# A change to a kernel

A Trainium2 kernel in raw Bass. Each change is traced through the code before it is run; then its result is given, and at the end why.

## The inputs

From the reference program:

~~~python
kernel_name = 'mk_adj_ffn_d1_adj_r2_e0c368'
~~~

The reference program's inputs, by name, type and shape:

~~~text
x: float32 [128, 64, 128]
adj: float32 [64, 64]
L0_gnn_W1: float32 [256, 128]
L0_gnn_b1: float32 [256]
L0_gnn_g1: float32 [256]
L0_gnn_be1: float32 [256]
L0_gnn_W2: float32 [128, 256]
L0_gnn_b2: float32 [128]
L0_gnn_g2: float32 [128]
L0_gnn_be2: float32 [128]
L0_ffn_router_w: float32 [8, 128]
L0_ffn_w1: float32 [8, 341, 128]
L0_ffn_w2: float32 [8, 128, 341]
L0_ffn_w3: float32 [8, 341, 128]
~~~

## The kernel

This version passes the check below. Parts that the changes do not touch are left out, as marked.

~~~python
import concourse.bass as bass
from concourse import mybir
from contextlib import ExitStack
P = 128
B, N, C = 128, 64, 128
TOK = B * N
T = TOK // P
GT = 4
GR = T // GT
GC = GT * P
QT = T // 4
HID = 256
HALVES = HID // P
E, TOPK, HF = 8, 2, 341
EPS = 1e-5
ACT_TILES = 2
CHUNKS = (20, 32, 12)
RING = 8
UNIT = 2
UNITS = RING // UNIT
SLOTS = tuple(-(-(TOPK * nt + E - 1) // RING) * RING for nt in CHUNKS)
NS = sum(SLOTS)
ROW = C + 1
HA = 342
HB = 2 * HF - HA
PAD = 512 - HA
KC = 114
KJ = (KC, KC, HF - 2 * KC)
def build(nc, x, adj, gw1, gw2, gvec, rw, w13, w2, out):
    f32, f32r, i32 = mybir.dt.float32, mybir.dt.float32r, mybir.dt.int32
    ACT, ALU, AX = mybir.ActivationFunctionType, mybir.AluOpType, mybir.AxisListType.X
    ds = bass.ds
    V, S = nc.vector, nc.scalar
    chunk0 = [sum(CHUNKS[:c]) for c in range(len(CHUNKS))]
    slot0 = [sum(SLOTS[:c]) for c in range(len(CHUNKS))]
    NTX, NSX = max(CHUNKS), max(SLOTS)
    G = [t // GT for t in chunk0] + [GR]
    MID = (G[1] + G[2]) // 2
    PARTS = ((0, G[1]), (G[1], MID), (MID, G[2]), (G[2], GR))
    sent = [nc.dram_tensor(f"sent{c}", [s * P, ROW], f32, kind="Internal").ap() for c, s in enumerate(SLOTS)]
    back = [nc.dram_tensor(f"back{c}", [s * P, C], f32, kind="Internal").ap() for c, s in enumerate(SLOTS)]
    with ExitStack() as ctx:
        def sb(name, shape, dt=f32):
            return ctx.enter_context(nc.sbuf_tensor(name, shape, dt))
        def sem(name):
            return ctx.enter_context(nc.semaphore(name))
        xs = sb("xs", [P, T, C])
        big = sb("big", [P, 2 * TOK + T])
        hid = [big[:, h * TOK:(h + 1) * TOK] for h in range(HALVES)]
        gout = hid[0]
        zrow = big[:, TOK:TOK + T * ROW].rearrange("p (t r) -> p t r", r=ROW)
        w13s = sb("w13s", [P, E * 2 * 2 * HF], f32r)
        w2s = sb("w2s", [KC, E * 3 * 2 * C], f32r)
        zTh, zTl = sb("zTh", [P, 2, P], f32r), sb("zTl", [P, 2, P], f32r)
# ... lines 55 to 57 left out
        def part(n):
            at[0] += n
            return arena[:, at[0] - n:at[0]]
# ... lines 61 to 65 left out
        zslot = part(RING * ROW).rearrange("p (s r) -> p s r", r=ROW)
# ... lines 67 to 69 left out
        ysl = part(RING * C).rearrange("p (s c) -> p s c", c=C)
        zTr = part(2 * GC).rearrange("p (b n) -> p b n", b=2)
        at[0] = lists_at
        tmp = [part(E * NTX) for _ in range(5)]
        pair = [part(TOPK * E * NTX), arena[:, lists_at:lists_at + TOPK * E * NTX]]
        so_e, slot_cmp = tmp[4][0:1, 0:NSX], arena[0:1, lists_at:lists_at + 4 * E * NTX]
        ran = part(E * NTX + 1)
        ident, ones = sb("ident", [P, P]), sb("ones", [P, P])
        blk, ahat = sb("blk", [P, P]), sb("ahat", [P, P])
        gw1s, gw2s = sb("gw1s", [P, HID]), sb("gw2s", [P, HALVES, C])
        vec, rws = sb("vec", [P, 9]), sb("rws", [P, E])
        b1, g1, be1 = vec[:, 0:2], vec[:, 2:4], vec[:, 4:6]
        b2, g2, be2 = vec[:, 6:7], vec[:, 7:8], vec[:, 8:9]
        zero = sb("zero", [P, ROW])
        st6 = sb("st6", [P, T, 6])
        hst = sb("hst", [P, HALVES, GR * 6])
        ost = sb("ost", [P, GR * 6])
        mean, rstd, nmr = sb("mean", [P, T]), sb("rstd", [P, T]), sb("nmr", [P, T])
        rv, rs, rt = sb("rv", [P, T]), sb("rs", [P, T]), sb("rt", [P, T])
        mv = sb("mv", [P, HALVES, 2])
# ... lines 90 to 94 left out
        idx = sb("idx", [P, TOPK, T], i32)
# ... lines 96 to 100 left out
        before = sb("before", [P, P])
        ps = ctx.enter_context(nc.psum_tensor("ps", [P, 8, 512], f32))
# ... lines 103 to 110 left out
        psz = ps[:, 4, 0:P]
        psh = ps[0:KC, 5, 0:3 * P]
        psy = [ps[:, b, 0:2 * C] for b in (6, 7)]
        x_in = [sem(f"x_in{q}") for q in range(4)]
        adj_in, par_in = sem("adj_in"), sem("par_in")
        stage13_in, stage2_in = sem("stage13_in"), sem("stage2_in")
        zeroed = sem("zeroed")
        consts, cleared = sem("consts"), sem("cleared")
        split = sem("split")
        stat_ok = sem("stat_ok")
        dseq = sem("dseq")
        root_in, root_out = sem("root_in"), sem("root_out")
        adj_col, adj_sc, adj_T, adj_ok = sem("adj_col"), sem("adj_sc"), sem("adj_T"), sem("adj_ok")
# ... lines 124 to 132 left out
        v2_ok, sel_ok, rank_mm = sem("v2_ok"), sem("sel_ok"), sem("rank_mm")
        routed, etab_ok = sem("routed"), sem("etab_ok")
        sent_k0, sent_k1 = [sem(f"sent_k0_{h}") for h in range(2)], sem("sent_k1")
        regate = sem("regate")
        slot_in = [sem(f"slot_in{u}") for u in range(UNITS)]
        slot_out = [sem(f"slot_out{u}") for u in range(UNITS)]
        zT_mm, zh_ok, zl_ok = sem("zT_mm"), sem("zh_ok"), sem("zl_ok")
        h13_mm, silu_ok, h_ok = sem("h13_mm"), sem("silu_ok"), sem("h_ok")
        hT_mm, hTh_ok, hTl_ok = sem("hT_mm"), sem("hTh_ok"), sem("hTl_ok")
        y_mm, y_lo, y_ev = sem("y_mm"), sem("y_lo"), sem("y_ev")
        got_k0, got_k1 = [sem(f"got_k0_{h}") for h in range(2)], sem("got_k1")
        stored = sem("stored")
        block = ctx.enter_context(nc.Block())
        @block.sync
        def _(sp):
            xv = x.rearrange("(t p) c -> p t c", p=P)
            def load_x(q):
                sp.dma_start(xs[:, q * QT:(q + 1) * QT, :], xv[:, q * QT:(q + 1) * QT, :]).then_inc(x_in[q], 16)
            sp.dma_start(blk[0:N, 0:N], adj).then_inc(adj_in, 16)
            sp.dma_start(blk[N:P, N:P], adj).then_inc(adj_in, 16)
            load_x(0)
            sp.dma_start(gw1s[:, :], gw1).then_inc(par_in, 16)
            sp.dma_start(vec[:, :], gvec).then_inc(par_in, 16)
            for q in range(1, 4):
                load_x(q)
            sp.dma_start(gw2s[:, :, :], gw2.rearrange("(h p) o -> p h o", p=P)).then_inc(par_in, 16)
            sp.dma_start(rws[:, :], rw).then_inc(par_in, 16)
            with sp.Fori(0, E) as e:
                sp.wait_ge(split, e * 4 + 1)
                sp.dma_start(st13, w13[:, ds(e * (2 * HF), 2 * HF)]).then_inc(stage13_in, 16)
                sp.dma_start(st2[0:KC, :].rearrange("p (j c) -> p j c", j=3)[:, 0:2, :],
                             w2[ds(e * HF, 2 * KC), :].rearrange("(j p) c -> p j c", p=KC)).then_inc(stage2_in, 16)
                sp.dma_start(st2[0:KJ[2], 2 * C:3 * C], w2[ds(e * HF + 2 * KC, KJ[2]), :]).then_inc(stage2_in, 16)
            def step(src, u, src_row, dst, dst_row, done):
                if done is not None:
                    sp.wait_ge(y_ev, done)
                if dst is not None:
                    sp.dma_start(dst[ds(dst_row, UNIT * P), :].rearrange("(s p) c -> p s c", p=P),
                                 ysl[:, UNIT * u:UNIT * u + UNIT, :]).then_inc(slot_out[u], 16)
                if src is not None:
                    sp.dma_start(zslot[:, UNIT * u:UNIT * u + UNIT, :],
                                 src[ds(src_row, UNIT * P), :].rearrange("(s p) c -> p s c", p=P)).then_inc(slot_in[u], 16)
            for c in range(len(CHUNKS)):
                sp.wait_ge(sent_k1, 16 * (chunk0[c] + CHUNKS[c]))
                for u in range(UNITS):
                    n = slot0[c] // UNIT + u
                    step(sent[c], u, u * UNIT * P,
                         back[c - 1] if c else None, (SLOTS[c - 1] - RING + u * UNIT) * P if c else None,
                         UNIT * (n - UNITS + 1) if c else None)
                with sp.Fori(1, SLOTS[c] // RING) as r:
                    for u in range(UNITS):
                        step(sent[c], u, r * (RING * P) + u * UNIT * P,
                             back[c], r * (RING * P) + (u * UNIT - RING) * P,
                             r * RING + (slot0[c] + u * UNIT - RING + UNIT))
            for u in range(UNITS):
                step(None, u, None, back[-1], (SLOTS[-1] - RING + u * UNIT) * P, NS - RING + (u + 1) * UNIT)
            ov = out.rearrange("(t p) c -> p t c", p=P)
            for c, nt in enumerate(CHUNKS):
                sp.wait_ge(got_k1, 16 * (chunk0[c] + nt))
                tiles = slice(chunk0[c], chunk0[c] + nt)
                sp.dma_start(ov[:, tiles, :], xs[:, tiles, :]).then_inc(stored, 16)
            sp.wait_ge(stored, 16 * len(CHUNKS))
        @block.gpsimd
        def _(gp):
            gp.memset(blk[0:N, N:P], 0.0).then_inc(cleared, 1)
            gp.memset(blk[N:P, 0:N], 0.0).then_inc(cleared, 1)
            gp.wait_ge(cleared, 2)
            gp.memset(st2, 0.0).then_inc(split, 1)
            gp.memset(zero[:, :], 0.0).then_inc(consts, 1)
            gp.memset(ident[:, :], 0.0).then_inc(consts, 1)
            gp.memset(ones[:, :], 1.0).then_inc(consts, 1)
            gp.iota(revi[:, :], [[-1, E]], base=E, channel_multiplier=0).then_inc(consts, 1)
            gp.iota(soi, [[1, NSX]], base=0, channel_multiplier=0).then_inc(consts, 1)
            gp.wait_ge(consts, 5)
            gp.affine_select(out=ident[:, :], in_=ident[:, :], compare_op=ALU.not_equal, fill=1.0,
                             base=0, pattern=[[-1, P]], channel_multiplier=1).then_inc(consts, 1)
            gp.affine_select(out=before[:, :], in_=zero[:, 0:P], compare_op=ALU.is_gt, fill=-1.0,
                             base=0, pattern=[[1, P]], channel_multiplier=-1).then_inc(consts, 1)
            gp.tensor_copy(rev[:, :], revi[:, :]).then_inc(consts, 1)
            gp.tensor_copy(so[:, :], soi).then_inc(consts, 1)
            with gp.Fori(0, E) as e:
                gp.wait_ge(stage13_in, e * 16 + 16)
                hi, lo = ds(e * (4 * HF), 2 * HF), ds(e * (4 * HF) + 2 * HF, 2 * HF)
# ... lines 216 to 219 left out
                parts = w2s[:, ds(e * (6 * C), 6 * C)].rearrange("p (j b c) -> p j b c", j=3, b=2)
                raw = st2[0:KC, :].rearrange("p (j c) -> p j c", j=3)
                gp.tensor_copy(parts[:, :, 0, :], raw).then_inc(split, 1)
                gp.wait_ge(split, e * 4 + 4)
                gp.tensor_tensor(parts[:, :, 1, :], raw, parts[:, :, 0, :].bitcast(f32), ALU.subtract).then_inc(split, 1)
            for c, s in enumerate(SLOTS):
                gp.dma_start(sent[c].rearrange("(p s) r -> p s r", p=P),
                             zero[:, :].unsqueeze(1).broadcast_to([P, s, ROW])).then_inc(zeroed, 16)
            gp.wait_ge(zeroed, 16 * len(CHUNKS))
            halves = [((t0, t0 + nt // 2), (t0 + nt // 2, t0 + nt)) for t0, nt in zip(chunk0, CHUNKS)]
            done0, got0 = [0, 0], [0, 0]
            for c, nt in enumerate(CHUNKS):
                gp.wait_ge(routed, c + 1)
                for k in range(TOPK):
                    for h, (a, b) in enumerate(halves[c]):
                        if k:
                            gp.wait_ge(sent_k0[h], 16 * done0[h])
                            gp.tensor_copy(zrow[:, a:b, C], gate2[:, a:b]).then_inc(regate, 1)
                            gp.wait_ge(regate, 2 * c + h + 1)
                        else:
                            done0[h] += b - a
                        for t in range(a, b):
                            gp.indirect_dma_start(sent[c], bass.IndirectOffsetOnAxis(idx[:, k, t:t + 1], 0),
                                                  zrow[:, t, :], None).then_inc(sent_k1 if k else sent_k0[h], 16)
            for c, nt in enumerate(CHUNKS):
                for u in range(UNITS):
                    gp.wait_ge(slot_out[u], 16 * ((slot0[c] + SLOTS[c]) // RING))
                for k in range(TOPK):
                    for h, (a, b) in enumerate(halves[c]):
                        if k:
                            gp.wait_ge(got_k0[h], 16 * got0[h])
                        else:
                            got0[h] += b - a
                        for t in range(a, b):
                            gp.indirect_dma_start(xs[:, t, :], None, back[c],
                                                  bass.IndirectOffsetOnAxis(idx[:, k, t:t + 1], 0),
                                                  compute_op=ALU.add).then_inc(got_k1 if k else got_k0[h], 16)
        @block.scalar
        def _(act):
            roots = [0]
            def root(cols):
                roots[0] += 1
                act.wait_ge(root_in, roots[0])
                S.activation(rs[:, cols], rv[:, cols], ACT.Sqrt).then_inc(root_out, 1)
            root(slice(0, 1))
            def ln_tile(g):
                if g >= 2 * QT // GT:
                    act.wait_ge(agg_mm, g - 2 * QT // GT + 1)
                for t in range((g + 1) * GT - ACT_TILES, (g + 1) * GT):
                    ins = S.activation(fring[:, t % (2 * QT), :], xs[:, t, :], ACT.Identity,
                                       bias=nmr[:, t:t + 1], scale=rstd[:, t:t + 1])
                ins.then_inc(f_act, 1)
            def agg_out(g, b, first=False):
                act.wait_ge(agg_mm, g + 1)
                if not first:
                    act.wait_ge(hid_mm, g * 2 - 2)
                S.activation(aggT[:, b, :], psA[b], ACT.Copy).then_inc(agg_ev, 1)
            def hid_out(g, b):
                for h in range(HALVES):
                    act.wait_ge(hid_mm, g * 2 + (h + 1))
                    S.activation(hid[h][:, ds(g * GC, GC)], psH[b][:, h, :], ACT.Identity,
                                 bias=b1[:, h:h + 1]).then_inc(hid_ev, 1)
            G1 = QT // GT
            root(slice(0, QT))
            act.wait_ge(nmr_ok, 1)
            for g in range(G1):
                ln_tile(g)
            act.wait_ge(par_in, 64)
            for g in range(GR):
                if g == G1 - 1:
                    root(slice(QT, T))
                    act.wait_ge(nmr_ok, 2)
                    ln_tile(g + 1)
                    ln_tile(g + 2)
# ... lines 294 to 300 left out
            root(slice(0, 2))
            act.wait_ge(bn1_ok, 1)
            with act.Fori(0, GR) as g:
                for h in range(HALVES):
                    S.activation(hid[h][:, ds(g * GC, GC)], hid[h][:, ds(g * GC, GC)], ACT.Relu,
                                 bias=bnsh[:, h:h + 1], scale=bnsc[:, h:h + 1]).then_inc(relu_ok, 1)
            root(slice(0, 1))
            act.wait_ge(bn2_ok, 1)
            def bn_apply(c):
                for g in range(chunk0[c] // GT, (chunk0[c] + CHUNKS[c]) // GT):
                    a = gout[:, g * GC:(g + 1) * GC]
                    S.activation(a, a, ACT.Identity, bias=bnsh[:, 2:3], scale=bnsc[:, 2:3]).then_inc(bnout, 1)
            def zr_out(g):
                act.wait_ge(zr_mm, g + 1)
                if g >= 2:
                    act.wait_ge(logit_mm, g - 1)
                S.activation(zTr[:, g % 2, :], psZ[g % 2], ACT.Copy).then_inc(zr_ev, 1)
            def scales(c):
                root(slice(chunk0[c], chunk0[c] + CHUNKS[c]))
            def exps(c):
                act.wait_ge(ex_in, c + 1)
                S.activation(tmp[1][:, 0:E * CHUNKS[c]], tmp[0][:, 0:E * CHUNKS[c]], ACT.Exp).then_inc(ex_out, 1)
                act.wait_ge(v2_ok, c + 1)
                S.activation(sm[:, 3, 0:CHUNKS[c]], sm[:, 2, 0:CHUNKS[c]], ACT.Exp).then_inc(ex_out, 1)
            def scales(p):
                root(slice(PARTS[p][0] * GT, PARTS[p][1] * GT))
            def pair_rows(p, exps_of=None):
                g0, g1 = PARTS[p]
                act.wait_ge(nmr_ok, 2 + p + 1)
                for g in range(g0, g1):
                    for t in range(g * GT, (g + 1) * GT - 1):
# ... lines 332 to 350 left out
            exps(2)
            def z_hi(g, i):
                act.wait_ge(zT_mm, g + 1)
                S.activation(zTh[:, i % 2, :], psz, ACT.Copy).then_inc(zh_ok, 1)
            def silu(g, i):
                act.wait_ge(h13_mm, g + 1)
                S.activation(sil[:, i % 2, :], ps13[i % 2][:, 0:HF], ACT.Silu).then_inc(silu_ok, 1)
            def hT_hi(g, i):
                act.wait_ge(hT_mm, g + 1)
                S.activation(hTh[:, i % 2, :], psh, ACT.Copy).then_inc(hTh_ok, 1)
            def y_low(g, i, used):
                act.wait_ge(y_mm, g + 1)
                if used is not None and i % UNIT == 0:
                    act.wait_ge(slot_out[i // UNIT], used)
                S.activation(ysl[:, i, :], psy[i % 2][:, C:2 * C], ACT.Copy, scale=zslot[:, i, C:ROW]).then_inc(y_lo, 1)
            z_hi(0, 0)
            for g in range(2 * RING):
                z_hi(g + 1, g + 1)
                silu(g, g)
                if g >= 1:
                    hT_hi(g - 1, g - 1)
                if g >= 2:
                    y_low(g - 2, (g - 2) % RING, 16 if g - 2 >= RING else None)
            with act.Fori(2, NS // RING - 1) as r:
                for i in range(RING):
                    g = r * RING + i
                    z_hi(g + 1, i + 1)
                    silu(g, i)
                    hT_hi(g - 1, i - 1)
                    y_low(g - 2, (i - 2) % RING, r * 16 if i >= 2 else r * 16 - 16)
            for i in range(RING + 2):
                g = NS - RING + i
                if i < RING - 1:
                    z_hi(g + 1, i + 1)
                if i < RING:
                    silu(g, i)
                if i < RING + 1:
                    hT_hi(g - 1, i - 1)
                y_low(g - 2, (i - 2) % RING, 16 * ((g - 2) // RING))
        @block.vector
        def _(dve):
            seq, roots, seen = [0], [0], [0]
            def link(ins):
                seq[0] += 1
                ins.then_inc(dseq, 1)
                dve.wait_ge(dseq, seq[0])
            def stats(groups):
                seen[0] += groups
                dve.wait_ge(stat_ok, seen[0])
            def rsqrt(dst, cols):
                roots[0] += 1
                a = rv[:, cols]
                dve.wait_ge(root_out, roots[0])
                link(V.reciprocal(dst, rs[:, cols]))
                link(V.tensor_tensor(rt[:, cols], dst, dst, ALU.mult))
                link(V.tensor_tensor(rt[:, cols], rt[:, cols], a, ALU.mult))
                link(V.tensor_scalar(rt[:, cols], rt[:, cols], -0.5, 1.5, ALU.mult, ALU.add))
                link(V.tensor_tensor(dst, dst, rt[:, cols], ALU.mult))
            dve.wait_ge(consts, 9)
            dve.wait_ge(cleared, 2)
            dve.wait_ge(adj_in, 32)
            link(V.tensor_tensor(blk[:, :], blk[:, :], ident[:, :], ALU.add))
            V.tensor_reduce(deg[:, 0:1], blk[:, :], AX, ALU.add).then_inc(adj_sc, 1)
            link(V.tensor_tensor(ahat[:, :], blk[:, :], ident[:, :], ALU.mult))
            link(V.tensor_reduce(deg[:, 1:2], ahat[:, :], AX, ALU.add))
            link(V.tensor_tensor(deg[:, 2:3], deg[:, 0:1], deg[:, 1:2], ALU.subtract))
            dve.wait_ge(adj_col, 1)
            V.tensor_tensor(rv[:, 0:1], psA[0][:, 0:1], deg[:, 2:3], ALU.add).then_inc(root_in, 1)
            rsqrt(deg[:, 3:4], slice(0, 1))
            V.tensor_scalar(blk[:, :], blk[:, :], deg[:, 3:4], None, ALU.mult).then_inc(adj_sc, 1)
            dve.wait_ge(adj_T, 1)
            V.tensor_scalar(ahat[:, :], psA[1][:, 0:P], deg[:, 3:4], None, ALU.mult).then_inc(adj_ok, 1)
            def ln_stats(t0, n):
                cols = slice(t0, t0 + n)
                s = st6[:, cols, :]
                link(V.tensor_tensor(rs[:, cols], s[:, :, 1], s[:, :, 4], ALU.subtract))
                link(V.tensor_tensor(rt[:, cols], rs[:, cols], rs[:, cols], ALU.mult))
                link(V.tensor_tensor(mean[:, cols], s[:, :, 1], s[:, :, 4], ALU.add))
                link(V.tensor_scalar(mean[:, cols], mean[:, cols], 0.5, None, ALU.mult))
                link(V.tensor_tensor(rv[:, cols], s[:, :, 2], s[:, :, 5], ALU.add))
                link(V.tensor_scalar(rv[:, cols], rv[:, cols], 1.0 / C, EPS, ALU.mult, ALU.add))
                V.scalar_tensor_tensor(rv[:, cols], rt[:, cols], 0.25, rv[:, cols], ALU.mult, ALU.add).then_inc(root_in, 1)
            def ln_scales(t0, n):
                cols = slice(t0, t0 + n)
                ln_stats(t0, n)
                rsqrt(rstd[:, cols], cols)
                V.scalar_tensor_tensor(nmr[:, cols], mean[:, cols], -1.0, rstd[:, cols], ALU.mult, ALU.mult).then_inc(nmr_ok, 1)
            def x_stats(q):
                dve.wait_ge(x_in[q], 16)
                for t in range(q * QT, (q + 1) * QT):
                    ins = V.bn_stats(st6[:, t, :], xs[:, t, :])
                ins.then_inc(stat_ok, 1)
            def ln_group(g):
                if g >= 2 * QT // GT:
                    dve.wait_ge(agg_mm, g - 2 * QT // GT + 1)
                for t in range(g * GT, (g + 1) * GT - ACT_TILES):
                    ins = V.tensor_scalar(fring[:, t % (2 * QT), :], xs[:, t, :],
                                          mean[:, t:t + 1], rstd[:, t:t + 1], ALU.subtract, ALU.mult)
                ins.then_inc(f_ready, 1)
            def hid_stats(g):
                for h in range(HALVES):
                    dve.wait_ge(hid_ev, g * 2 + h + 1)
                    ins = V.bn_stats(hst[:, h, g * 6:(g + 1) * 6], hid[h][:, g * GC:(g + 1) * GC])
                ins.then_inc(stat_ok, 1)
# ... lines 455 to 469 left out
            def bn_finish(n, gamma, beta, at, done):
                V.tensor_scalar(rv[:, 0:n], mv[:, 0:n, 1], EPS, None, ALU.add).then_inc(root_in, 1)
                rsqrt(rstd[:, 0:n], slice(0, n))
                link(V.tensor_tensor(bnsc[:, at:at + n], rstd[:, 0:n], gamma, ALU.mult))
                link(V.tensor_tensor(rt[:, 0:n], mv[:, 0:n, 0], bnsc[:, at:at + n], ALU.mult))
                V.tensor_tensor(bnsh[:, at:at + n], beta, rt[:, 0:n], ALU.subtract).then_inc(done, 1)
# ... lines 476 to 478 left out
            def gout_out(g, b):
                dve.wait_ge(out_mm, g + 1)
                a = gout[:, ds(g * GC, GC)]
                V.tensor_scalar(a, psA[b], b2, None, ALU.add).then_inc(out_ev, 1)
                dve.wait_ge(out_ev, g + 1)
                V.bn_stats(ost[:, ds(g * 6, 6)], a).then_inc(stat_ok, 1)
# ... lines 485 to 490 left out
            def residuals(p):
                g0, g1 = PARTS[p]
                for g in range(g0, g1):
                    dve.wait_ge(outT_mm, g + 1)
                    a = xs[:, g * GT:(g + 1) * GT, :].rearrange("p t c -> p (t c)")
                    V.tensor_tensor(a, psT[g % 3], a, ALU.add).then_inc(x2_ok, 1)
                    if g > g0:
                        row_stats(g - 1)
                row_stats(g1 - 1).then_inc(stat_ok, 1)
                stats(1)
            def row_stats(g):
                dve.wait_ge(x2_ok, g + 1)
                for t in range(g * GT, (g + 1) * GT):
                    ins = V.bn_stats(st6[:, t, :], xs[:, t, :])
                return ins
            def route(c):
# ... lines 507 to 519 left out
                V.tensor_tensor(et(d), lg.rearrange("p t e -> p e t"), over_e(mx), ALU.subtract).then_inc(ex_in, 1)
                dve.wait_ge(ex_in, c + 1)
                link(V.scalar_tensor_tensor(et(key), et(d), 0.0, over_t(rev[:, :]), ALU.is_equal, ALU.mult))
                link(V.tensor_reduce(k1, te(key), AX, ALU.max))
                link(V.tensor_tensor(et(m1), over_t(rev[:, :]), over_e(k1), ALU.is_equal))
                link(V.scalar_tensor_tensor(pf, m1, -1e30, d, ALU.mult, ALU.add))
                V.tensor_reduce(v2, te(pf), AX, ALU.max).then_inc(v2_ok, 1)
                dve.wait_ge(v2_ok, c + 1)
                link(V.tensor_tensor(et(key), et(pf), over_e(v2), ALU.is_equal))
                link(V.tensor_tensor(et(key), et(key), over_t(rev[:, :]), ALU.mult))
                link(V.tensor_reduce(k1, te(key), AX, ALU.max))
                link(V.tensor_tensor(et(m2), over_t(rev[:, :]), over_e(k1), ALU.is_equal))
                V.tensor_tensor(both, m1, m2, ALU.add).then_inc(sel_ok, 1)
                dve.wait_ge(ex_out, 2 * c + 2)
                link(V.tensor_reduce(s, te(ex), AX, ALU.add))
                link(V.scalar_tensor_tensor(den, s, 1e-9, e2, ALU.mult, ALU.add))
# ... lines 536 to 541 left out
                starts = ran[:, 0:n].rearrange("p (e t) -> p e t", t=nt)[:, :, 0]
                dve.wait_ge(rank_mm, c + 1)
                link(V.tensor_tensor_scan(ran[:, 1:n + 1], ones[:, 0:1].broadcast_to([P, n]), tot, 0.0, ALU.mult, ALU.add))
                link(V.tensor_tensor(cn, ends, starts, ALU.subtract))
# ... lines 546 to 552 left out
                with nc.allow_low_precision(reason="places are whole numbers below 2**24"):
# ... lines 554 to 556 left out
                    V.tensor_reduce(idx[:, :, t0:t0 + nt], places.rearrange("p k (e t) -> p k t e", t=nt),
                                    AX, ALU.add).then_inc(routed, 1)
                dve.wait_ge(routed, c + 1)
                cmp = slot_cmp[:, 0:E * ns].rearrange("p (s e) -> p s e", e=E)
                link(V.tensor_tensor(cmp, so[0:1, 0:ns].unsqueeze(2).broadcast_to([1, ns, E]),
                                     cum[0:1, :].unsqueeze(1).broadcast_to([1, ns, E]), ALU.is_ge))
                link(V.tensor_reduce(so_e[:, 0:ns], cmp, AX, ALU.add))
                V.tensor_scalar(etab[0:1, slot0[c]:slot0[c] + ns], so_e[:, 0:ns], float(E - 1), None, ALU.min).then_inc(etab_ok, 1)
            link(V.memset(ran[:, 0:1], 0.0))
            def pair_rows(p):
                g0, g1 = PARTS[p]
                residuals(p)
                ln_scales(g0 * GT, (g1 - g0) * GT)
                for t in range(g0 * GT + GT - 1, g1 * GT, GT):
                    V.tensor_scalar(zrow[:, t, 0:C], xs[:, t, :], mean[:, t:t + 1], rstd[:, t:t + 1],
                                    ALU.subtract, ALU.mult).then_inc(z_dve, 1)
# ... lines 573 to 578 left out
            route(2)
            dve.wait_ge(etab_ok, len(CHUNKS))
            link(V.memset(hsl[:, :, HF:3 * KC], 0.0))
            def z_lo(g, i):
                dve.wait_ge(zh_ok, g + 1)
                V.tensor_tensor(zTl[:, i % 2, :], psz, zTh[:, i % 2, :].bitcast(f32), ALU.subtract).then_inc(zl_ok, 1)
            def gated(g, i):
                dve.wait_ge(silu_ok, g + 1)
                V.tensor_tensor(hsl[:, i % 2, 0:HF], ps13[i % 2][:, HF:2 * HF], sil[:, i % 2, :], ALU.mult).then_inc(h_ok, 1)
            def hT_lo(g, i):
                dve.wait_ge(hTh_ok, g + 1)
                V.tensor_tensor(hTl[:, i % 2, :], psh, hTh[:, i % 2, :].bitcast(f32), ALU.subtract).then_inc(hTl_ok, 1)
            def y_out(g, i):
                dve.wait_ge(y_lo, g + 1)
                V.scalar_tensor_tensor(ysl[:, i, :], psy[i % 2][:, 0:C], zslot[:, i, C:ROW], ysl[:, i, :],
                                       ALU.mult, ALU.add).then_inc(y_ev, 1)
            z_lo(0, 0)
            for g in range(RING):
                z_lo(g + 1, g + 1)
                gated(g, g)
                if g >= 1:
# ... lines 600 to 612 left out
                    z_lo(g + 1, i + 1)
                if i < RING:
                    gated(g, i)
                if i < RING + 1:
                    hT_lo(g - 1, i - 1)
                y_out(g - 2, (i - 2) % RING)
        @block.tensor
        def _(pe):
            mm = nc.tensor.matmul
            dve_sc = [0]
            pe.wait_ge(adj_sc, 1)
            mm(psA[0][:, 0:1], blk[:, :], ones[:, 0:1], start=True, stop=True).then_inc(adj_col, 1)
            pe.wait_ge(adj_sc, 2)
            nc.tensor.transpose(psA[1][:, 0:P], blk[:, :], ident[:, :]).then_inc(adj_T, 1)
            pe.wait_ge(adj_ok, 1)
            pe.wait_ge(par_in, 64)
            def agg(g, b, ring, first=False):
                pe.wait_ge(f_ready, g + 1)
                pe.wait_ge(f_act, g + 1)
                if not first:
                    pe.wait_ge(agg_ev, g - 1)
                for u in range(GT):
                    ins = mm(psA[b][:, u * P:(u + 1) * P], fring[:, ring + u, :], ahat[:, :], start=True, stop=True)
                ins.then_inc(agg_mm, 1)
            def hidden(g, b, first=False):
                pe.wait_ge(agg_ev, g + 1)
                if not first:
                    pe.wait_ge(hid_ev, g * 2 - 2)
                for h in range(HALVES):
                    mm(psH[b][:, h, :], gw1s[:, h * P:(h + 1) * P], aggT[:, b, :], start=True, stop=True).then_inc(hid_mm, 1)
            agg(0, 0, 0, True)
            for g in range(GR):
# ... lines 645 to 647 left out
            def graph_out(g, b):
                pe.wait_ge(out_ev, g - 1)
                for h in range(HALVES):
                    pe.wait_ge(relu_ok, g * 2 + (h + 1))
                    ins = mm(psA[b], gw2s[:, h, :], hid[h][:, ds(g * GC, GC)], start=(h == 0), stop=(h == HALVES - 1))
                ins.then_inc(out_mm, 1)
# ... lines 654 to 658 left out
            with pe.Fori(1, GR // 2) as j:
                graph_out(j * 2, 0)
                graph_out(j * 2 + 1, 1)
            def back_to_rows(*groups):
                for g in range(*groups):
                    pe.wait_ge(bnout, g + 1)
                    if g >= 3:
                        pe.wait_ge(x2_ok, g - 2)
                    for u in range(GT):
                        ins = nc.tensor.transpose(psT[g % 3][:, u * P:(u + 1) * P],
                                                  gout[:, g * GC + u * P:g * GC + (u + 1) * P], ident[:, :])
                    ins.then_inc(outT_mm, 1)
            def z_cols(g, b, first=False):
                pe.wait_ge(z_ok, g + 1)
                pe.wait_ge(z_dve, g + 1)
                if not first:
                    pe.wait_ge(zr_ev, g - 1)
                for u in range(GT):
                    ins = nc.tensor.transpose(psZ[b][:, u * P:(u + 1) * P], zrow[:, g * GT + u, 0:C], ident[:, :])
                ins.then_inc(zr_mm, 1)
            def logits(g, b, c):
                pe.wait_ge(zr_ev, g + 1)
                for u in range(GT):
                    ins = mm(psL[c % 2][:, ds((g * GT + (u - chunk0[c])) * E, E)], zTr[:, b, u * P:(u + 1) * P],
                             rws[:, :], start=True, stop=True)
                ins.then_inc(logit_mm, 1)
            def ranks(c):
                n = E * CHUNKS[c]
                pe.wait_ge(sel_ok, c + 1)
                if c:
                    pe.wait_ge(routed, c)
                mm(psR[:, 0:n], before[:, :], tmp[3][:, 0:n], start=True, stop=True)
                mm(psR[:, n:2 * n], ones[:, :], tmp[3][:, 0:n], start=True, stop=True).then_inc(rank_mm, 1)
            def columns(p, c, rows=None, ranks_of=None):
                g0, g1 = PARTS[p]
# ... lines 694 to 714 left out
            def zT(g, i, turn, first=False):
                if not first:
                    pe.wait_ge(zl_ok, g)
                if i % UNIT == 0:
                    pe.wait_ge(slot_in[i // UNIT], turn)
                nc.tensor.transpose(psz, zslot[:, i, 0:C], ident[:, :]).then_inc(zT_mm, 1)
            def w13_at(e, part, c0, n):
                return w13s[:, ds(e * (4 * HF) + (part * 2 * HF + c0), n)]
            def w2_at(e, j, k):
                return w2s[0:k, ds(e * (6 * C) + j * 2 * C, 2 * C)]
            def h13(g, i, e):
                b = i % 2
                cols = ((ps13[b][:, 0:HA], 0, HA), (ps13[b][:, HA:2 * HF], HA, HB))
                for z, part, st, sp_ in ((zTh, 0, True, False), (zTh, 1, False, False), (zTl, 0, False, True)):
                    for o, c0, n in cols:
                        ins = mm(o, z[:, b, :], w13_at(e, part, c0, n), start=st, stop=sp_)
                ins.then_inc(h13_mm, 1)
            def hT(g, i, first=False):
                pe.wait_ge(h_ok, g + 1)
                if not first:
                    pe.wait_ge(hTl_ok, g)
                for j in range(3):
                    ins = nc.tensor.transpose(psh[:, j * P:(j + 1) * P], hsl[:, i % 2, j * KC:(j + 1) * KC], ident[:, :])
                ins.then_inc(hT_mm, 1)
            def y(g, i, e, first=False):
                if not first:
                    pe.wait_ge(y_ev, g - 1)
                for j, k in enumerate(KJ):
                    for h in (hTh, hTl):
                        ins = mm(psy[i % 2], h[0:k, i % 2, j * P:(j + 1) * P], w2_at(e, j, k),
                                 start=(j == 0 and h is hTh), stop=(j == 2 and h is hTl))
                ins.then_inc(y_mm, 1)
            def experts(g, n):
                return nc.values_load_multi_w_load_instructions(
                    etab[0:1, ds(g, n)], engines=(mybir.EngineType.PE,), min_val=0, max_val=E - 1,
                    skip_runtime_bounds_check_because="the table is clamped to E - 1 and counts from 0")[1]
            def addresses(e, e2):
                if e is not None:
                    for part in range(2):
                        for c0, n in ((0, HA), (HA, HB)):
                            pe.lower_ap(w13_at(e, part, c0, n))
                if e2 is not None:
                    for j, k in enumerate(KJ):
                        pe.lower_ap(w2_at(e2, j, k))
# ... lines 759 to 768 left out
            HR = RING // 2
# ... lines 770 to 800 left out
def kernel(x, adj, L0_gnn_W1, L0_gnn_b1, L0_gnn_g1, L0_gnn_be1, L0_gnn_W2, L0_gnn_b2, L0_gnn_g2, L0_gnn_be2,
# ... lines 802 to 822 left out
    args = [nc.dram_tensor(k, v.shape, mybir.dt.from_np(v.dtype), kind="ExternalInput").ap() for k, v in arrays.items()]
    out = nc.dram_tensor("out_rows", (TOK, C), mybir.dt.float32, kind="ExternalOutput").ap()
# ... lines 825 to 828 left out
~~~

## The check

Each version is built for the chip and then run in the instruction-level simulator with its race detector on. The run must end, and the outputs must be finite and agree with the reference within bounds. A version can fail by a data race, a semaphore race, a deadlock, NaN or inf, wrong values, a read of memory that it has not written, or a refusal by the build. The simulator fills memory that was never written with NaN and refuses most reads of bytes that still belong to an earlier tile.

## Change 1, to the kernel above

~~~diff
--- before.py
+++ after.py
@@ -20,7 +20,7 @@
 UNITS = RING // UNIT
 SLOTS = tuple(-(-(TOPK * nt + E - 1) // RING) * RING for nt in CHUNKS)
 NS = sum(SLOTS)
-ROW = C + 1
+ROW = C + 2
 HA = 342
 HB = 2 * HF - HA
 PAD = 512 - HA
@@ -38,14 +38,16 @@
     MID = (G[1] + G[2]) // 2
     PARTS = ((0, G[1]), (G[1], MID), (MID, G[2]), (G[2], GR))
     sent = [nc.dram_tensor(f"sent{c}", [s * P, ROW], f32, kind="Internal").ap() for c, s in enumerate(SLOTS)]
-    back = [nc.dram_tensor(f"back{c}", [s * P, C], f32, kind="Internal").ap() for c, s in enumerate(SLOTS)]
+    back = nc.dram_tensor("back", [SLOTS[0] * P, C], f32, kind="Internal").ap()
+    home = [None] + [nc.dram_tensor(f"home{c}", [(TOPK * CHUNKS[c] + 1) * P, C], f32, kind="Internal").ap()
+                     for c in range(1, len(CHUNKS))]
     with ExitStack() as ctx:
         def sb(name, shape, dt=f32):
             return ctx.enter_context(nc.sbuf_tensor(name, shape, dt))
         def sem(name):
             return ctx.enter_context(nc.semaphore(name))
         xs = sb("xs", [P, T, C])
-        big = sb("big", [P, 2 * TOK + T])
+        big = sb("big", [P, 2 * TOK + 2 * T])
         hid = [big[:, h * TOK:(h + 1) * TOK] for h in range(HALVES)]
         gout = hid[0]
         zrow = big[:, TOK:TOK + T * ROW].rearrange("p (t r) -> p t r", r=ROW)
@@ -74,13 +76,16 @@
         pair = [part(TOPK * E * NTX), arena[:, lists_at:lists_at + TOPK * E * NTX]]
         so_e, slot_cmp = tmp[4][0:1, 0:NSX], arena[0:1, lists_at:lists_at + 4 * E * NTX]
         ran = part(E * NTX + 1)
+        def home_of(g):
+            return big[:, (g - G[1]) * GT * TOPK * C:(g - G[1] + 1) * GT * TOPK * C].rearrange(
+                "p (t k c) -> p t k c", k=TOPK, c=C)
         ident, ones = sb("ident", [P, P]), sb("ones", [P, P])
         blk, ahat = sb("blk", [P, P]), sb("ahat", [P, P])
         gw1s, gw2s = sb("gw1s", [P, HID]), sb("gw2s", [P, HALVES, C])
         vec, rws = sb("vec", [P, 9]), sb("rws", [P, E])
         b1, g1, be1 = vec[:, 0:2], vec[:, 2:4], vec[:, 4:6]
         b2, g2, be2 = vec[:, 6:7], vec[:, 7:8], vec[:, 8:9]
-        zero = sb("zero", [P, ROW])
+        blank = sb("blank", [P, ROW])
         st6 = sb("st6", [P, T, 6])
         hst = sb("hst", [P, HALVES, GR * 6])
         ost = sb("ost", [P, GR * 6])
@@ -114,7 +119,7 @@
         x_in = [sem(f"x_in{q}") for q in range(4)]
         adj_in, par_in = sem("adj_in"), sem("par_in")
         stage13_in, stage2_in = sem("stage13_in"), sem("stage2_in")
-        zeroed = sem("zeroed")
+        zeroed, blanked = sem("zeroed"), sem("blanked")
         consts, cleared = sem("consts"), sem("cleared")
         split = sem("split")
         stat_ok = sem("stat_ok")
@@ -136,11 +141,14 @@
         regate = sem("regate")
         slot_in = [sem(f"slot_in{u}") for u in range(UNITS)]
         slot_out = [sem(f"slot_out{u}") for u in range(UNITS)]
+        slot_home = [sem(f"slot_home{u}") for u in range(UNITS)]
         zT_mm, zh_ok, zl_ok = sem("zT_mm"), sem("zh_ok"), sem("zl_ok")
         h13_mm, silu_ok, h_ok = sem("h13_mm"), sem("silu_ok"), sem("h_ok")
         hT_mm, hTh_ok, hTl_ok = sem("hT_mm"), sem("hTh_ok"), sem("hTl_ok")
         y_mm, y_lo, y_ev = sem("y_mm"), sem("y_lo"), sem("y_ev")
         got_k0, got_k1 = [sem(f"got_k0_{h}") for h in range(2)], sem("got_k1")
+        dest_ok, home_in = sem("dest_ok"), sem("home_in")
+        summed, added, last_in = sem("summed"), sem("added"), sem("last_in")
         stored = sem("stored")
         block = ctx.enter_context(nc.Block())
         @block.sync
@@ -163,42 +171,65 @@
                 sp.dma_start(st2[0:KC, :].rearrange("p (j c) -> p j c", j=3)[:, 0:2, :],
                              w2[ds(e * HF, 2 * KC), :].rearrange("(j p) c -> p j c", p=KC)).then_inc(stage2_in, 16)
                 sp.dma_start(st2[0:KJ[2], 2 * C:3 * C], w2[ds(e * HF + 2 * KC, KJ[2]), :]).then_inc(stage2_in, 16)
-            def step(src, u, src_row, dst, dst_row, done):
-                if done is not None:
-                    sp.wait_ge(y_ev, done)
-                if dst is not None:
-                    sp.dma_start(dst[ds(dst_row, UNIT * P), :].rearrange("(s p) c -> p s c", p=P),
-                                 ysl[:, UNIT * u:UNIT * u + UNIT, :]).then_inc(slot_out[u], 16)
-                if src is not None:
-                    sp.dma_start(zslot[:, UNIT * u:UNIT * u + UNIT, :],
-                                 src[ds(src_row, UNIT * P), :].rearrange("(s p) c -> p s c", p=P)).then_inc(slot_in[u], 16)
-            for c in range(len(CHUNKS)):
+            def load(c, u, row):
+                sp.dma_start(zslot[:, UNIT * u:UNIT * u + UNIT, :],
+                             sent[c][ds(row, UNIT * P), :].rearrange("(s p) r -> p s r", p=P)).then_inc(slot_in[u], 16)
+            def store_back(u, row, done):
+                sp.wait_ge(y_ev, done)
+                sp.dma_start(back[ds(row, UNIT * P), :].rearrange("(s p) c -> p s c", p=P),
+                             ysl[:, UNIT * u:UNIT * u + UNIT, :]).then_inc(slot_out[u], 16)
+            def rows_sent(c):
                 sp.wait_ge(sent_k1, 16 * (chunk0[c] + CHUNKS[c]))
+            RP = RING * P
+            rows_sent(0)
+            for u in range(UNITS):
+                load(0, u, u * UNIT * P)
+            with sp.Fori(1, SLOTS[0] // RING) as r:
                 for u in range(UNITS):
-                    n = slot0[c] // UNIT + u
-                    step(sent[c], u, u * UNIT * P,
-                         back[c - 1] if c else None, (SLOTS[c - 1] - RING + u * UNIT) * P if c else None,
-                         UNIT * (n - UNITS + 1) if c else None)
-                with sp.Fori(1, SLOTS[c] // RING) as r:
-                    for u in range(UNITS):
-                        step(sent[c], u, r * (RING * P) + u * UNIT * P,
-                             back[c], r * (RING * P) + (u * UNIT - RING) * P,
-                             r * RING + (slot0[c] + u * UNIT - RING + UNIT))
+                    store_back(u, r * RP + (u * UNIT - RING) * P, r * RING + (u * UNIT + UNIT - RING))
+                    load(0, u, r * RP + u * UNIT * P)
+            rows_sent(1)
             for u in range(UNITS):
-                step(None, u, None, back[-1], (SLOTS[-1] - RING + u * UNIT) * P, NS - RING + (u + 1) * UNIT)
+                store_back(u, (SLOTS[0] - RING + u * UNIT) * P, SLOTS[0] - RING + u * UNIT + UNIT)
+                load(1, u, u * UNIT * P)
+            with sp.Fori(1, SLOTS[1] // RING) as r:
+                for u in range(UNITS):
+                    sp.wait_ge(slot_home[u], r * 32)
+                    load(1, u, r * RP + u * UNIT * P)
+            rows_sent(2)
             ov = out.rearrange("(t p) c -> p t c", p=P)
-            for c, nt in enumerate(CHUNKS):
-                sp.wait_ge(got_k1, 16 * (chunk0[c] + nt))
-                tiles = slice(chunk0[c], chunk0[c] + nt)
-                sp.dma_start(ov[:, tiles, :], xs[:, tiles, :]).then_inc(stored, 16)
-            sp.wait_ge(stored, 16 * len(CHUNKS))
+            def store(g, groups=1):
+                sp.dma_start(ov[:, g * GT:(g + groups) * GT, :], xs[:, g * GT:(g + groups) * GT, :]).then_inc(stored, 16)
+            def load_home(g, c, done):
+                rows = home[c][(g - G[c]) * GT * TOPK * P:(g + 1 - G[c]) * GT * TOPK * P, :]
+                sp.dma_start(home_of(g), rows.rearrange("(t p k) c -> p t k c", p=P, k=TOPK)).then_inc(done, 16)
+            for r in range(SLOTS[2] // RING):
+                for u in range(UNITS):
+                    sp.wait_ge(slot_home[u], 32 * (SLOTS[1] // RING + r))
+                    load(2, u, r * RP + u * UNIT * P)
+                    n = r * UNITS + u - UNITS
+                    if 0 <= n < G[2] - G[1]:
+                        load_home(G[1] + n, 1, home_in)
+            sp.wait_ge(got_k1, 16 * CHUNKS[0])
+            store(0, G[1])
+            for g in range(G[1], G[2]):
+                sp.wait_ge(added, g - G[1] + 1)
+                store(g)
+            for u in range(UNITS):
+                sp.wait_ge(slot_home[u], 32 * ((NS - SLOTS[0]) // RING))
+            for g in range(G[2], GR):
+                load_home(g, 2, last_in)
+            for g in range(G[2], GR):
+                sp.wait_ge(added, g - G[1] + 1)
+                store(g)
+            sp.wait_ge(stored, 16 * (1 + GR - G[1]))
         @block.gpsimd
         def _(gp):
             gp.memset(blk[0:N, N:P], 0.0).then_inc(cleared, 1)
             gp.memset(blk[N:P, 0:N], 0.0).then_inc(cleared, 1)
             gp.wait_ge(cleared, 2)
             gp.memset(st2, 0.0).then_inc(split, 1)
-            gp.memset(zero[:, :], 0.0).then_inc(consts, 1)
+            gp.memset(blank[:, :], 0.0).then_inc(consts, 1)
             gp.memset(ident[:, :], 0.0).then_inc(consts, 1)
             gp.memset(ones[:, :], 1.0).then_inc(consts, 1)
             gp.iota(revi[:, :], [[-1, E]], base=E, channel_multiplier=0).then_inc(consts, 1)
@@ -206,7 +237,7 @@
             gp.wait_ge(consts, 5)
             gp.affine_select(out=ident[:, :], in_=ident[:, :], compare_op=ALU.not_equal, fill=1.0,
                              base=0, pattern=[[-1, P]], channel_multiplier=1).then_inc(consts, 1)
-            gp.affine_select(out=before[:, :], in_=zero[:, 0:P], compare_op=ALU.is_gt, fill=-1.0,
+            gp.affine_select(out=before[:, :], in_=blank[:, 0:P], compare_op=ALU.is_gt, fill=-1.0,
                              base=0, pattern=[[1, P]], channel_multiplier=-1).then_inc(consts, 1)
             gp.tensor_copy(rev[:, :], revi[:, :]).then_inc(consts, 1)
             gp.tensor_copy(so[:, :], soi).then_inc(consts, 1)
@@ -223,8 +254,12 @@
                 gp.wait_ge(split, e * 4 + 4)
                 gp.tensor_tensor(parts[:, :, 1, :], raw, parts[:, :, 0, :].bitcast(f32), ALU.subtract).then_inc(split, 1)
             for c, s in enumerate(SLOTS):
-                gp.dma_start(sent[c].rearrange("(p s) r -> p s r", p=P),
-                             zero[:, :].unsqueeze(1).broadcast_to([P, s, ROW])).then_inc(zeroed, 16)
+                gp.wait_ge(zeroed, 16 * c)
+                gp.iota(blank[:, C + 1:ROW].bitcast(i32), [[0, 1]], base=TOPK * CHUNKS[c] * P,
+                        channel_multiplier=1).then_inc(blanked, 1)
+                gp.wait_ge(blanked, c + 1)
+                gp.dma_start(sent[c].rearrange("(s p) r -> p s r", p=P),
+                             blank[:, :].unsqueeze(1).broadcast_to([P, s, ROW])).then_inc(zeroed, 16)
             gp.wait_ge(zeroed, 16 * len(CHUNKS))
             halves = [((t0, t0 + nt // 2), (t0 + nt // 2, t0 + nt)) for t0, nt in zip(chunk0, CHUNKS)]
             done0, got0 = [0, 0], [0, 0]
@@ -235,25 +270,45 @@
                         if k:
                             gp.wait_ge(sent_k0[h], 16 * done0[h])
                             gp.tensor_copy(zrow[:, a:b, C], gate2[:, a:b]).then_inc(regate, 1)
-                            gp.wait_ge(regate, 2 * c + h + 1)
                         else:
                             done0[h] += b - a
+                        gp.iota(zrow[:, a:b, C + 1].bitcast(i32), [[TOPK * P, b - a]],
+                                base=(a - chunk0[c]) * TOPK * P + k, channel_multiplier=TOPK).then_inc(dest_ok, 1)
+                        if k:
+                            gp.wait_ge(regate, 2 * c + h + 1)
+                        gp.wait_ge(dest_ok, 4 * c + 2 * k + h + 1)
                         for t in range(a, b):
                             gp.indirect_dma_start(sent[c], bass.IndirectOffsetOnAxis(idx[:, k, t:t + 1], 0),
                                                   zrow[:, t, :], None).then_inc(sent_k1 if k else sent_k0[h], 16)
-            for c, nt in enumerate(CHUNKS):
-                for u in range(UNITS):
-                    gp.wait_ge(slot_out[u], 16 * ((slot0[c] + SLOTS[c]) // RING))
-                for k in range(TOPK):
-                    for h, (a, b) in enumerate(halves[c]):
-                        if k:
-                            gp.wait_ge(got_k0[h], 16 * got0[h])
-                        else:
-                            got0[h] += b - a
-                        for t in range(a, b):
-                            gp.indirect_dma_start(xs[:, t, :], None, back[c],
-                                                  bass.IndirectOffsetOnAxis(idx[:, k, t:t + 1], 0),
-                                                  compute_op=ALU.add).then_inc(got_k1 if k else got_k0[h], 16)
+            gathers = [(k, h, t) for k in range(TOPK) for h, (a, b) in enumerate(halves[0]) for t in range(a, b)]
+            def scatter(i, c, y_count):
+                gp.wait_ge(y_ev, y_count)
+                gp.indirect_dma_start(home[c], bass.IndirectOffsetOnAxis(zslot[:, i, C + 1:ROW].bitcast(i32), 0),
+                                      ysl[:, i, :], None, bounds_check=TOPK * CHUNKS[c] * P - 1,
+                                      oob_is_err=False).then_inc(slot_home[i // UNIT], 16)
+            for n in range(SLOTS[1]):
+                if n == RING:
+                    for u in range(UNITS):
+                        gp.wait_ge(slot_out[u], 16 * (SLOTS[0] // RING))
+                scatter(n % RING, 1, slot0[1] + n + 1)
+                if RING <= n < RING + len(gathers):
+                    k, h, t = gathers[n - RING]
+                    if k and t == halves[0][h][0]:
+                        gp.wait_ge(got_k0[h], 16 * (halves[0][h][1] - halves[0][h][0]))
+                    gp.indirect_dma_start(xs[:, t, :], None, back, bass.IndirectOffsetOnAxis(idx[:, k, t:t + 1], 0),
+                                          compute_op=ALU.add).then_inc(got_k1 if k else got_k0[h], 16)
+            for n in range(SLOTS[2]):
+                scatter(n % RING, 2, slot0[2] + n + 1)
+                if n >= RING and n - RING < 2 * (G[2] - G[1]):
+                    g, step = G[1] + (n - RING) // 2, (n - RING) % 2
+                    y = home_of(g)
+                    if step == 0:
+                        gp.wait_ge(home_in, 16 * (g - G[1] + 1))
+                        gp.tensor_tensor(y[:, :, 0, :], y[:, :, 0, :], y[:, :, 1, :], ALU.add).then_inc(summed, 1)
+                    else:
+                        gp.wait_ge(summed, g - G[1] + 1)
+                        a = xs[:, g * GT:(g + 1) * GT, :]
+                        gp.tensor_tensor(a, a, y[:, :, 0, :], ALU.add).then_inc(added, 1)
         @block.scalar
         def _(act):
             roots = [0]
@@ -358,26 +413,33 @@
             def hT_hi(g, i):
                 act.wait_ge(hT_mm, g + 1)
                 S.activation(hTh[:, i % 2, :], psh, ACT.Copy).then_inc(hTh_ok, 1)
-            def y_low(g, i, used):
+            R0 = SLOTS[0] // RING
+            def y_low(g, i, turn, by_pool=False):
                 act.wait_ge(y_mm, g + 1)
-                if used is not None and i % UNIT == 0:
-                    act.wait_ge(slot_out[i // UNIT], used)
-                S.activation(ysl[:, i, :], psy[i % 2][:, C:2 * C], ACT.Copy, scale=zslot[:, i, C:ROW]).then_inc(y_lo, 1)
-            z_hi(0, 0)
-            for g in range(2 * RING):
-                z_hi(g + 1, g + 1)
-                silu(g, g)
-                if g >= 1:
-                    hT_hi(g - 1, g - 1)
-                if g >= 2:
-                    y_low(g - 2, (g - 2) % RING, 16 if g - 2 >= RING else None)
-            with act.Fori(2, NS // RING - 1) as r:
+                if i % UNIT == 0 and by_pool:
+                    act.wait_ge(slot_home[i // UNIT], turn * 32 - R0 * 32)
+                elif i % UNIT == 0 and not (isinstance(turn, int) and turn == 0):
+                    act.wait_ge(slot_out[i // UNIT], turn * 16)
+                S.activation(ysl[:, i, :], psy[i % 2][:, C:2 * C], ACT.Copy, scale=zslot[:, i, C:C + 1]).then_inc(y_lo, 1)
+            def turn(r, old=False, new=False):
                 for i in range(RING):
                     g = r * RING + i
                     z_hi(g + 1, i + 1)
                     silu(g, i)
-                    hT_hi(g - 1, i - 1)
-                    y_low(g - 2, (i - 2) % RING, r * 16 if i >= 2 else r * 16 - 16)
+                    if i or not (isinstance(r, int) and r == 0):
+                        hT_hi(g - 1, i - 1)
+                    if i >= 2:
+                        y_low(g - 2, i - 2, r, new)
+                    elif not (isinstance(r, int) and r == 0):
+                        y_low(g - 2, i + RING - 2, r - 1, old)
+            z_hi(0, 0)
+            turn(0)
+            turn(1)
+            with act.Fori(2, R0 + 1) as r:
+                turn(r)
+            turn(R0 + 1, old=False, new=True)
+            with act.Fori(R0 + 2, NS // RING - 1) as r:
+                turn(r, old=True, new=True)
             for i in range(RING + 2):
                 g = NS - RING + i
                 if i < RING - 1:
@@ -386,7 +448,7 @@
                     silu(g, i)
                 if i < RING + 1:
                     hT_hi(g - 1, i - 1)
-                y_low(g - 2, (i - 2) % RING, 16 * ((g - 2) // RING))
+                y_low(g - 2, (i - 2) % RING, (g - 2) // RING, True)
         @block.vector
         def _(dve):
             seq, roots, seen = [0], [0], [0]
@@ -590,7 +652,7 @@
                 V.tensor_tensor(hTl[:, i % 2, :], psh, hTh[:, i % 2, :].bitcast(f32), ALU.subtract).then_inc(hTl_ok, 1)
             def y_out(g, i):
                 dve.wait_ge(y_lo, g + 1)
-                V.scalar_tensor_tensor(ysl[:, i, :], psy[i % 2][:, 0:C], zslot[:, i, C:ROW], ysl[:, i, :],
+                V.scalar_tensor_tensor(ysl[:, i, :], psy[i % 2][:, 0:C], zslot[:, i, C:C + 1], ysl[:, i, :],
                                        ALU.mult, ALU.add).then_inc(y_ev, 1)
             z_lo(0, 0)
             for g in range(RING):
@@ -616,6 +678,13 @@
                 if i < RING + 1:
                     hT_lo(g - 1, i - 1)
                 y_out(g - 2, (i - 2) % RING)
+            dve.wait_ge(added, G[2] - G[1])
+            for g in range(G[2], GR):
+                y = home_of(g)
+                dve.wait_ge(last_in, 16 * (g - G[2] + 1))
+                link(V.tensor_tensor(y[:, :, 0, :], y[:, :, 0, :], y[:, :, 1, :], ALU.add))
+                a = xs[:, g * GT:(g + 1) * GT, :]
+                V.tensor_tensor(a, a, y[:, :, 0, :], ALU.add).then_inc(added, 1)
         @block.tensor
         def _(pe):
             mm = nc.tensor.matmul
~~~

### Trace

1. Hunks in order.
   - `ROW = C + 2`: rows of `sent`, `zrow`, `zslot` and the blank row become 130 wide. Column 129 is an index.
   - `back` shrinks to chunk 0; `home[1]`, `home[2]` are new DRAM buffers; `big` grows by T columns; `home_of(g)` views `big`; `zero` becomes `blank`.
   - New semaphores: `blanked`, `slot_home[u]`, `dest_ok`, `home_in`, `summed`, `added`, `last_in`.
   - Sync queue: `step` is split into `load` and `store_back`; `load_home` and stores per group are added.
   - Pool: iotas for pads and destinations, scatters to `home`, chunk 0 gathers interleaved, chunk 1 sums.
   - Scalar: `y_low` waits on `slot_out` or `slot_home`. Vector: gate slice, chunk 2 sums.

2. Constants. SLOTS: 47 rounds up to 48, 71 to 72, 31 to 32, so NS = 152. Turns are 6, 9, 4, and 19 in all. G = [0, 5, 13, 16].

3. Does column 129 hold the right number? `base=(a - chunk0[c]) * TOPK * P + k, channel_multiplier=TOPK` with step 256 gives (t - chunk0)·256 + 2p + k, matching `"(t p k) c -> p t k c"`. For k = 1 the overwrite follows `gp.wait_ge(sent_k0[h], 16 * done0[h])`, so the k = 0 reads are over, and `dest_ok` is waited at 4c+2k+h+1 before the scatters. Pads carry 256·CHUNKS[c] + p, beyond `bounds_check=TOPK * CHUNKS[c] * P - 1`, so they are dropped. Each blank iota follows the earlier fill (`zeroed` at 16c) and precedes its own (`blanked`).

4. Does `home_of` overlap live data? Groups 5..12 take columns 0..8191, which is `gout`; groups 13..15 take 8192..11263, over `zrow` tiles 0..23. The loads come after `rows_sent(2)`, so those rows were sent and the transposes that read `gout` precede chunk 2's routing. `zrow` ends at 8192 + 64·130 = 16512, the new width of `big`. The gate write in `route` and the arena total are partly left out, and nothing is inferred from them.

5. Are the `ysl` reuse waits right? For `turn(0)` no wait; `turn(1)` has i < 2 on turn 0 with no wait and i >= 2 on `slot_out` 16. The loop reaches r = 6, waiting for 96, and `slot_out[u]` ends at 6·16 = 96. `turn(7, old=False, new=True)` waits 96 for i < 2 and `slot_home` 32 after that. The dynamic loop runs 8..17, and the tail uses turns 17 and 18, up to 384. Two scatters per unit and turn give 32, so these counts agree.

6. Does `zslot` reuse hold? `load(1, u)` on trip r waits `slot_home[u]` at 32r; the scatter itself waited `y_ev`, behind every other reader of that slot. Chunk 2 turn r waits 32(9 + r). The scatters of a next turn need that load first, so every such wait is for a complete total.

7. Can it deadlock? `y_low` of slot s follows `z_hi` of s + 3. Reloading unit 3 needs slots 6 and 7, which need slot 10, in unit 1 of the next turn, loaded earlier. Pool at chunk 2, n = 8, waits `home_in` 16; sync issues that load at r = 1, u = 0 after scatters 0 and 1. For m = 4 the load needs scatters 8 and 9, and Pool waits at n = 16. For m = 7 it needs 14 and 15, with Pool at 22. No cycle appears. The gathers occupy n = 8..47 of 72.

8. Is `home` complete before it is read? At r = 0 sync waits all four `slot_home[u]` at 288, the whole of chunk 1, before the first `load_home` at r = 1. Chunk 2 waits 32·13 = 416 on all four. Every token fills both k rows, so no unwritten row is read.

9. What do the intermediate `home_in` waits prove? Sync at r = 1 issues `load_home(5, 1, home_in)`, waits `slot_home[1]` at 320, issues a `load` and then `load_home(6, 1, home_in)`. That `slot_home` wait concerns scatters 2 and 3 and says nothing of load 5 having landed. Loads 5 to 7 can therefore be in flight together, all adding to `home_in`. Pool waits `gp.wait_ge(home_in, 16 * (g - G[1] + 1))`, that is 16 first. The Trainium skill's DMA page says a transfer increments once for each of up to 16 engines that finish independently, and that two transfers in flight on one semaphore let a wait for the first pass on the second's increments. So the count of 16 alone does not show that `home_of(5)` has landed.

10. Could queue order save it? Both come from the sync queue, with 128 partitions outermost, so all 16 engines take part. The same page says completion is not FIFO per issuing engine: engine 0 may post for load 6 while engine 15 has not posted for load 5. Queue order alone does not close this.

11. The end is plainer:
    `for g in range(G[2], GR): load_home(g, 2, last_in)` issues three loads back to back with no wait between. Vector waits `16 * (g - G[2] + 1)`, so 16, 32, 48. At 16 and 32 the increments of any of the three can meet the wait. Only 48 is a full total.

12. Are the unchanged waits of that kind too? `x_in` has one semaphore per quarter, loaded back to back, and `par_in` is waited only at 64. `sent_k1` is waited at 320 with later sends to come, but chunk 1's k = 1 sends follow a full `sent_k0[h]` wait on transfers behind chunk 0's on all 16 SWDGE engines, whose increments are strongly ordered. No such gate stands between the `last_in` loads.

13. The rest, briefly. `summed` orders the two Pool adds. Vector adds to `added` only after it reached 8. `got_k0[h]` at 160 and `got_k1` at 320 are full totals. `stored` ends at 16·12 = 192, with 1 + 8 + 3 stores. The Pool operands are SBUF tensors, and none touches PSUM.

14. Weighing. Data layout, counts and slot cycles hold. The fault is several HWDGE loads sharing `last_in`, certain to overlap in issue, with waits at partial sums; the waits on `home_in` are met first. The forecast is a semaphore race. The doubt is whether the detector treats transfers of one sync queue as completing in order.

Verdict before the run: it fails with a semaphore race (chance of passing: 27 in 100).

### Result

The version failed with a semaphore race.

~~~text
SemaphoreRace: DVE (I-3179) waits for semaphore $184 last_in >= 16, which can be met by SP (I-290) (incremented it to 16) and also by SP (I-292) (incremented it to 48): on hardware the wait may pass after either.
~~~

## Trying a fix

Step 11 found this fault: DVE (I-3179) is the first `last_in` wait, for 16; SP (I-290) and SP (I-292), which brought the count to 16 and 48, are loads of the back-to-back trio. Step 9 names the same sharing of `home_in`, changed here too.

~~~diff
--- before.py
+++ after.py
@@ -148,6 +148,6 @@
         y_mm, y_lo, y_ev = sem("y_mm"), sem("y_lo"), sem("y_ev")
         got_k0, got_k1 = [sem(f"got_k0_{h}") for h in range(2)], sem("got_k1")
-        dest_ok, home_in = sem("dest_ok"), sem("home_in")
-        summed, added, last_in = sem("summed"), sem("added"), sem("last_in")
+        dest_ok, home_in = sem("dest_ok"), [sem(f"home_in{n}") for n in range(G[2] - G[1])]
+        summed, added, last_in = sem("summed"), sem("added"), [sem(f"last_in{n}") for n in range(GR - G[2])]
         stored = sem("stored")
         block = ctx.enter_context(nc.Block())
@@ -210,5 +210,5 @@
                     n = r * UNITS + u - UNITS
                     if 0 <= n < G[2] - G[1]:
-                        load_home(G[1] + n, 1, home_in)
+                        load_home(G[1] + n, 1, home_in[n])
             sp.wait_ge(got_k1, 16 * CHUNKS[0])
             store(0, G[1])
@@ -219,5 +219,5 @@
                 sp.wait_ge(slot_home[u], 32 * ((NS - SLOTS[0]) // RING))
             for g in range(G[2], GR):
-                load_home(g, 2, last_in)
+                load_home(g, 2, last_in[g - G[2]])
             for g in range(G[2], GR):
                 sp.wait_ge(added, g - G[1] + 1)
@@ -304,5 +304,5 @@
                     y = home_of(g)
                     if step == 0:
-                        gp.wait_ge(home_in, 16 * (g - G[1] + 1))
+                        gp.wait_ge(home_in[g - G[1]], 16)
                         gp.tensor_tensor(y[:, :, 0, :], y[:, :, 0, :], y[:, :, 1, :], ALU.add).then_inc(summed, 1)
                     else:
@@ -682,5 +682,5 @@
             for g in range(G[2], GR):
                 y = home_of(g)
-                dve.wait_ge(last_in, 16 * (g - G[2] + 1))
+                dve.wait_ge(last_in[g - G[2]], 16)
                 link(V.tensor_tensor(y[:, :, 0, :], y[:, :, 0, :], y[:, :, 1, :], ALU.add))
                 a = xs[:, g * GT:(g + 1) * GT, :]
~~~

Each of the eight `home_in` and three `last_in` loads gets its own semaphore, so every wait for 16 is a full total that only its own load can meet. The list sizes 13 - 5 and 16 - 13 match the indices. Nine more semaphores are needed; the message's $184 suggests that they fit within 256. Issue order is untouched, so no new deadlock is expected. A later fault hidden by this one remains the main risk. Chance of passing: 84 in 100.

The patched version passed the check.

The run confirms that a semaphore for each load closes the reported race, and that nine more semaphores fit; it was not run on a chip. The patch cures the fault: each wait for 16 is now met by its own load alone. It adds no order between loads and gives up no overlap or part of the change, only nine semaphores. Both lists were patched together, so the run does not prove that `home_in` needed it.

## Why change 1 failed

A wait for a count is safe from an increment that it did not count if that increment is ordered after the wait, or after the increments that it counted. The third load of the closing loop is ordered after neither, and nothing else shows Vector that the first has landed. The Trainium skill's DMA page gives the ground: engines count one by one, and completion is not FIFO per issuing engine.

These loads are new. Before the change the rows came back by Pool gathers, each half's second pass behind a full total on `got_k0[h]`.

A chip is open to the same harm. Vector could add `home_of(13)` rows that have not landed, and the page reports stale partitions measured from such a shared count.

The trace in hindsight. Step 11 decided it.

Step 14 says of `home_in` that it is "met first". In running order that is so, since Vector waits for `added` at 8 before its `last_in` waits. The message names `last_in` alone. The checker let the `home_in` waits pass. Loads 5 to 8 all add to one semaphore, and the patched version removes that sharing as well.

Recounted, these numbers hold: 48, 72 and 32 slots, 288 and 416 on `slot_home`, 192 on `stored`.

The closing doubt is settled for the `last_in` loads: the detector does not let a count of 16 stand for the first of them, although all three are transfers of one sync queue. Step 4 set aside the left-out lines of `route` and the arena without resting on them.

To carry over. When several DMA loads add to one semaphore, check each wait on it: one that leaves out some increments is safe if each of those is ordered after the wait or after the increments that it counted. A wait between the loads helps only if it gives that order, which the `slot_home[1]` wait between loads 5 and 6 does not.
